# Transformer block: token attention, channel attention, top-2 mixture of experts

A Trainium2 kernel in raw Bass, and a series of changes to it. Each change is traced through the code, then its result is given.

The first stage walks eight batches through `schedule`, which every engine replays in the same order: normalisation two batches ahead, projections one batch ahead, attention on the current batch, channel attention one batch behind and routing two behind. Activation and DVE split the projected values into three bf16 parts in `QP`, SP stores them to the DRAM tensor `qs`, and DMAs load them back into the operands `OPA` and `OPB` that PE multiplies. Pool fills the constant buffers with memsets, all but `HALF`'s counted by `setup_pool`, and computes the inverse roots by `pow`. Semaphores such as `q_written`, `op_loaded` and `pre_free` count per batch, and their waits name the total that the work up to that point must have added. Two later stages run the routed experts and the final normalisation.

## The inputs

The reference program's inputs, by name, type and shape:

~~~text
L0_attn_x: float32 [8, 512, 256]
L0_attn_Wqk_t: float32 [256, 256]
L0_attn_Wv_t: float32 [256, 256]
L0_attn_Wo_t: float32 [256, 256]
L0_attn_tau_t: float32 [16, 1, 1]
L0_attn_Wqk_c: float32 [256, 256]
L0_attn_Wv_c: float32 [256, 256]
L0_attn_Wo_c: float32 [256, 256]
L0_attn_tau_c: float32 [8, 1, 1]
L0_attn_ln1_w: float32 [256]
L0_attn_ln1_b: float32 [256]
L0_attn_ln2_w: float32 [256]
L0_attn_ln2_b: float32 [256]
L0_attn_gamma1: float32 [256]
L0_attn_gamma2: float32 [256]
L0_ffn_w_router: float32 [256, 8]
L0_ffn_w1: float32 [8, 256, 1024]
L0_ffn_b1: float32 [8, 1024]
L0_ffn_w2: float32 [8, 1024, 256]
L0_ffn_b2: float32 [8, 256]
~~~

## The kernel

This version passes the check below. Parts that the changes do not touch are left out, as marked.

~~~python
import math
import struct
from contextlib import ExitStack
import numpy as np
import concourse.bass as bass
from concourse import mybir
B, N, D = 8, 512, 256
H, DH = 16, 16
CH, CDH = 8, 32
NE, HID = 8, 1024
EPS = 1e-5
P = 128
C = N // P
KC = D // P
TOK = B * N
SUB = 256
HALVES = SUB // P
SUBTILES = (2 * TOK + NE * (SUB - 1)) // SUB
PAIRS = 2 * TOK // (2 * SUB)
SINGLES = SUBTILES - 2 * PAIRS
NUNITS = PAIRS + SINGLES
BLOCKS = HALVES * SUBTILES
STEPS_E = TOK // SUB
VE = 2 * NE
ROW = D + 4
W1ROW = (D + 1) * HID // P
W2ROW = HID * D // P + D
GROUPS = H // 4
SETS = 2 * GROUPS
UNITS = 4 * SETS
KA = 102
PRE_USES, POST_USES = 7, 22
BANK = POST_USES // 2
LOADS = 16 * 11
STORES = 16 * (3 * KC + 1)
CONST = {}
_at = 0
for _name, _width in [("ident", P), ("lower", P), ("ones", P), ("neg_half", P), ("indicator", 2 * H),
                      ("iota8", 4 * NE), ("region", 4 * NE), ("token", B * C), ("steps", NE * STEPS_E),
                      ("before", VE * VE), ("regions", VE), ("expert_steps", VE), ("unit", SUBTILES),
                      ("offset", SUBTILES), ("single", 3 * SINGLES), ("lane", 1), ("lanes", HALVES),
# ... lines 42 to 44 left out
NCONST = _at
VEC = {}
# ... lines 47 to 51 left out
NVEC = _at
EARLY_AT = {9: ['norm1']}
PRE_AT = {0: ['xt0'], 1: ['xt1'], 2: ['qk0'], 3: ['qk1'], 7: ['sq'], 14: ['v0'], 15: ['v1']}
POST_AT = {2: ['residual'], 3: ['untok0'], 4: ['untok1', 'ontok'], 5: ['proj'], 7: ['x2t'], 8: ['qkc'], 9: ['gram', 'clear'], 10: ['dist'], 11: ['mix', 'weff'], 12: ['chan']}
LATE_AT = {1: ['z3t'], 2: ['logits'], 3: ['prefix']}
STEPS = [name for at in (EARLY_AT, PRE_AT, POST_AT, LATE_AT) for names in at.values() for name in names]
def schedule(eng, own):
    do = dict.fromkeys(STEPS + ["att", "att_end", "drain"], lambda *_: None)
    do.update(own)
    def body(b, par, att=True, early=False, pre=False, post=False, late=False, first=False):
        for pos in range(2 * SETS):
            if att:
                do["att"](b, par, pos, first)
            for flag, at, of, of_par in ((early, EARLY_AT, b + 2, par), (pre, PRE_AT, b + 1, 1 - par), (late, LATE_AT, b - 2, par),
                                         (post, POST_AT, b - 1, 1 - par)):
                for name in at.get(pos, []):
                    if flag:
                        do[name](of, of_par)
            if att:
                do["att_end"](b, par, pos, first)
    body(-2, 0, att=False, early=True)
    body(-1, 1, att=False, early=True, pre=True)
    body(0, 0, early=True, pre=True, first=True)
    body(1, 1, early=True, pre=True, post=True)
    with eng.Fori(0, B // 2 - 2) as lap:
        b = 2 * lap + 2
        body(b, 0, early=True, pre=True, post=True, late=True)
        body(b + 1, 1, early=True, pre=True, post=True, late=True)
    body(B - 2, 0, pre=True, post=True, late=True)
    body(B - 1, 1, post=True, late=True)
    do["drain"](B - 1, 1)
    body(B, 0, att=False, post=True, late=True)
    body(B + 1, 1, att=False, late=True)
def at_least(eng, sem, value):
    if not isinstance(value, int) or value > 0:
        eng.wait_ge(sem, value)
def wait_alone(eng, sem, value, spare):
    eng.wait_ge(sem, value)
    eng.sem_inc(spare, 1)
class Chain:
    def __init__(self, eng, sem, per):
        self.eng, self.sem, self.per, self.n, self.b = eng, sem, per, 0, 0
    def did(self, ins):
        ins.then_inc(self.sem, 1)
        self.n += 1
    def at(self, b):
        assert self.n in (0, self.per), (self.n, self.per)
        self.b, self.n = b, 0
    def wait(self, spare=None):
        self.eng.wait_ge(self.sem, self.b * self.per + self.n)
        if spare is not None:
            self.eng.sem_inc(spare, 1)
def program(nc, x, weights, vecs, consts, experts1, experts2, out):
    f32, bf16, i32, u32 = mybir.dt.float32, mybir.dt.bfloat16, mybir.dt.int32, mybir.dt.uint32
    ACT, ALU, AX = mybir.ActivationFunctionType, mybir.AluOpType, mybir.AxisListType
    ds = bass.ds
    IND = bass.IndirectOffsetOnAxis
    qs = nc.dram_tensor("q_parts", (KC, 3, DH, H // KC, N), bf16, kind="Internal").ap()
    ns = nc.dram_tensor("norm_parts", (3, H, N), bf16, kind="Internal").ap()
    rows = nc.dram_tensor("expert_rows", (NE * TOK, ROW), f32, kind="Internal").ap()
    ys = nc.dram_tensor("choice_rows", (2 * TOK + SUBTILES * SUB, D), f32, kind="Internal").ap()
    outer = ExitStack()
    with outer:
        def make(ctx):
            return (lambda n, s, d: ctx.enter_context(nc.sbuf_tensor(n, s, d)),
                    lambda n, s, d: ctx.enter_context(nc.psum_tensor(n, s, d)),
                    lambda n: ctx.enter_context(nc.semaphore(n)))
        sb, _, sem = make(outer)
        alone = sem("alone")
        X = sb("X", [P, B * C, D], f32)
        KT = sb("KT", [P, NCONST], f32)
        COUNT = sb("COUNT", [P, C + 1, NE], f32)
        RI = sb("RI", [P, SUBTILES, HALVES], i32)
        WI = sb("WI", [P, NUNITS], i32)
        OK = sb("OK", [P, SUBTILES, HALVES], f32)
        DUMP = sb("DUMP", [P, SUBTILES, HALVES], f32)
        FE = sb("FE", [P, SUBTILES], f32)
# ... lines 129 to 150 left out
        STATS = 2 * C
        mix = ExitStack()
        with mix:
            sb, pb, sem = make(mix)
            W = sb("W", [P, 6, KC, D], f32)
            wqk, wv, wo, wqkc, wvt, woc = range(6)
            VV = sb("VV", [P, NVEC], f32)
            MU = sb("MU", [P, B * C], f32)
            RS = sb("RS", [P, B * C], f32)
            ST = sb("ST", [P, C, 6], f32)
            MV = sb("MV", [P, C, 2], f32)
            SM = sb("SM", [P, 4, 2, C], f32)
            Z1 = sb("Z1", [P, C, D], f32)
            XT = sb("XT", [P, KC, N], f32)
            QF = sb("QF", [P, KC, N], f32)
            QR = sb("QR", [P, KC, N], f32)
            QP = sb("QP", [P, KC, 3, N], bf16)
            SQ = sb("SQ", [P, KC, N], f32)
            NF = sb("NF", [H, 2, N], f32)
            NP = sb("NP", [H, 3, N], bf16)
            OPA = sb("OPA", [KA, 2, 8 * N], bf16)
            OPB = sb("OPB", [KA, 2, 8 * N], bf16)
            VA = sb("VA", [P, 2, C, H, 32], f32)
            E = sb("E", [P, 2, 4, 2, N], f32)
            OT = sb("OT", [P, GROUPS, N], f32)
            ON = sb("ON", [P, C, D], f32)
            REC = sb("REC", [P, C, H], f32)
            OTN = sb("OTN", [P, KC, N], f32)
# ... lines 179 to 183 left out
            GS = sb("GS", [P, 2, P], f32)
            DG = sb("DG", [P, 2, P], f32)
            L = sb("L", [P, 2, CDH], f32)
            LX = sb("LX", [P, 2, CDH], f32)
            LS = sb("LS", [P, 4, 2], f32)
            AT = sb("AT", [P, 2, P], f32)
            MB = sb("MB", [P, KC, D], f32)
            WE = sb("WE", [P, KC, D], f32)
            PAY = sb("PAY", [P, C, ROW], f32)
            ZERO = sb("ZERO", [P, C * ROW], f32)
            LG = sb("LG", [P, C, NE], f32)
            PR = sb("PR", [P, C, NE], f32)
            R4 = sb("R4", [P, 3, C], f32)
            TOP = sb("TOP", [P, C, NE], f32)
            TI = sb("TI", [P, C, NE], u32)
            TF = sb("TF", [P, C, NE], f32)
            OH = sb("OH", [P, 3, C, NE], f32)
            PX = sb("PX", [P, 2, C, NE], f32)
            RK = sb("RK", [P, 3, C, NE], f32)
            SF = sb("SF", [P, 2, C], f32)
            SLOT = sb("SLOT", [P, 2, C], i32)
            PS = pb("PS", [P, 2, 2, N], f32)
            PO = pb("PO", [P, N], f32)
            PA = pb("PA", [P, N], f32)
            PB = pb("PB", [P, 2, N], f32)
# ... lines 209 to 211 left out
            x_loaded, v_loaded, w_loaded, x_rest = sem("x_loaded"), sem("v_loaded"), sem("w_loaded"), sem("x_rest")
            setup_done, setup_pool, early_links = sem("setup_done"), sem("setup_pool"), sem("early_links")
            pre_links, post_links = sem("pre_links"), sem("post_links")
            z1_ready, rs_ready = sem("z1_ready"), sem("rs_ready")
            qf_ready, sq_ready, qp_ready, np_ready = sem("qf_ready"), sem("sq_ready"), sem("qp_ready"), sem("np_ready")
            pre_full, pre_free = sem("pre_full"), sem("pre_free")
            post_full = sem("post_full")
            post_free = [sem("post_free0"), sem("post_free1")]
            q_written = sem("q_written")
            op_loaded = [sem(f"op_loaded{g}") for g in range(GROUPS)]
            s_full, e_ready, pv_done, po_read = sem("s_full"), sem("e_ready"), sem("pv_done"), sem("po_read")
            on_ready, otn_ready, z2_ready, x2t_ready = sem("on_ready"), sem("otn_ready"), sem("z2_ready"), sem("x2t_ready")
            qc_ready, dg_ready, l_ready, lx_ready, at_ready = (sem("qc_ready"), sem("dg_ready"), sem("l_ready"),
                                                              sem("lx_ready"), sem("at_ready"))
            mb_ready, we_ready, z3_ready, z3t_ready = sem("mb_ready"), sem("we_ready"), sem("z3_ready"), sem("z3t_ready")
            lg_ready, pr_ready, oh_ready, slot_ready = sem("lg_ready"), sem("pr_ready"), sem("oh_ready"), sem("slot_ready")
            table_links = sem("table_links")
            rows_clear, x1_ready, x1_links = sem("rows_clear"), sem("x1_ready"), sem("x1_links")
            half_ready = sem("half_ready")
            sent, rows_free = sem("sent"), sem("rows_free")
            HALF = sb("HALF", [P, 2, C], f32)
            WARM = sb("WARM", [P, C], f32)
            var1_ready, root1_ready = sem("var1_ready"), sem("root1_ready")
            var2_ready, root2_ready = sem("var2_ready"), sem("root2_ready")
            def emptied(eng, b, j):
                eng.wait_ge(post_free[j % 2], BANK * b + j // 2 + 2)
            def operand(tile, g):
                first = g % 2 * 4
                return tile[:, g // 2, :].rearrange("p (h n) -> p h n", h=H // KC)[:, first:first + 4]
            def load_keys(eng, g):
                a, first = operand(OPA, g), g % 2 * 4
                v = qs[g // 2].rearrange("k d h n -> (k d) h n")[:, first:first + 4]
                for at, parts in ((0, 3), (3, 2), (5, 1)):
                    eng.dma_start(a[DH * at:DH * (at + parts)], v[0:DH * parts]).then_inc(op_loaded[g], 16)
                eng.dma_start(a[6 * DH:6 * DH + 3], ns[:, 4 * g:4 * g + 4, :]).then_inc(op_loaded[g], 16)
            def load_queries(eng, g):
                o, first = operand(OPB, g), g % 2 * 4
                for at, part in ((5, 2), (4, 1), (3, 1), (2, 0), (1, 0), (0, 0)):
                    eng.dma_start(o[DH * at:DH * at + DH], qs[g // 2][part][:, first:first + 4]).then_inc(op_loaded[g], 16)
                eng.dma_start(o[6 * DH + 3:6 * DH + 6], ns[:, 4 * g:4 * g + 4, :]).then_inc(op_loaded[g], 16)
            def bank(b, j):
                if isinstance(b, int) and b == 0 and j in (1, 2):
                    return PB[:, j - 1, :]
                return PA[:, :]
            block = mix.enter_context(nc.Block())
            @block.sync
            def _(sp):
                xv = x.rearrange("(b p c) e -> b p c e", p=P, c=C)
                sp.dma_start(X[:, 0:C, :], xv[0]).then_inc(x_loaded, 16)
                sp.dma_start(VV[:, :], vecs).then_inc(v_loaded, 16)
                sp.dma_start(KT[:, :], consts).then_inc(v_loaded, 16)
                sp.dma_start(W[:, :, :, :], weights.rearrange("p (w k n) -> p w k n", w=6, k=KC)).then_inc(w_loaded, 16)
                for b in range(1, B):
                    sp.dma_start(X[:, C * b:C * b + C, :], xv[b]).then_inc(x_rest, 16)
                sp.wait_ge(setup_pool, 6)
                def store(b, m):
                    wait_alone(sp, qp_ready, KC * b + m + 1, alone)
                    for g in (2 * m, 2 * m + 1):
                        at_least(sp, op_loaded[g], LOADS * b)
                    for k in range(3):
                        sp.dma_start(qs[m][k].rearrange("d h n -> h d n"), QP[:, m, k, :]).then_inc(q_written, 16)
                def store_norms(b):
                    at_least(sp, np_ready, b + 1)
                    sp.dma_start(ns.rearrange("x h n -> h x n"), NP[:, :, :]).then_inc(q_written, 16)
                def load(b, m):
                    wait_alone(sp, q_written, STORES * (b + 1), alone)
                    at_least(sp, s_full, UNITS * b - UNITS // 2 * (1 - m))
                    for g in (2 * m, 2 * m + 1):
                        load_keys(sp, g)
                        if not (isinstance(b, int) and b == 0 and g == 0):
                            load_queries(sp, g)
                def att(b, par, pos, first):
                    if pos == 0:
                        load(b, 1)
                do = {"att": att}
                def clear(b, par):
                    at_least(sp, rows_free, b + 1)
                    sp.dma_start(rows.rearrange("(e b p r) f -> b p e (r f)", e=NE, b=B, p=P)[ds(b, 1)]
                                 .rearrange("a p e f -> (a p) e f"),
                                 ZERO[:, :].unsqueeze(1).to_broadcast([P, NE, C * ROW])).then_inc(rows_clear, 16)
                do["clear"] = clear
                def sq(b, par):
# ... lines 294 to 297 left out
                do["sq"] = sq
                schedule(sp, do)
            @block.gpsimd
            def _(pool):
                g = nc.gpsimd
                pool.sem_inc(rows_free, 1)
                two_ones = struct.unpack("<f", struct.pack("<I", 0x3F803F80))[0]
                g.memset(HALF[:, :, :], -0.5).then_inc(half_ready, 1)
                pool.wait_ge(half_ready, 1)
                g.memset(OPA[6 * DH:KA, :, :].bitcast(f32), two_ones).then_inc(setup_pool, 1)
                pool.wait_ge(setup_pool, 1)
                g.memset(AT[:, :, :], 0.0).then_inc(setup_pool, 1)
                g.memset(ZERO[:, :], 0.0).then_inc(setup_pool, 1)
                g.memset(COUNT[:, :, :], 0.0).then_inc(setup_pool, 1)
                def rest_of_setup():
                    pool.wait_ge(z1_ready, 1)
                    pool.wait_ge(setup_pool, 4)
                    g.memset(OPB[6 * DH:KA, :, :].bitcast(f32), two_ones).then_inc(setup_pool, 1)
                    pool.wait_ge(setup_pool, 5)
                    g.memset(VA[:, :, :, :, :], 1.0).then_inc(setup_pool, 1)
                do = {}
                def qk(m):
                    def step(b, par):
                        pool.wait_ge(qf_ready, KC * b + m + 1)
                        g.tensor_tensor(SQ[:, m, :], QF[:, m, :], QF[:, m, :], ALU.mult).then_inc(sq_ready, 1)
                    return step
                do["qk0"], do["qk1"] = qk(0), qk(1)
                def residual(b, par):
                    at_least(pool, z3_ready, b)
                    mus, rss = SM2[:, 4, :], SM2[:, 5, :]
                    pool.wait_ge(rs_ready, b + 1)
                    g.tensor_copy(mus, MU[:, ds(C * b, C)]).then_inc(x1_links, 1)
                    g.tensor_copy(rss, RS[:, ds(C * b, C)]).then_inc(x1_links, 1)
                    pool.wait_ge(x1_links, 2 * b + 2)
                    g.tensor_tensor(X1[:, :, :], X[:, ds(C * b, C), :], mus.unsqueeze(2).to_broadcast([P, C, D]), ALU.subtract
                                    ).then_inc(x1_ready, 1)
                    pool.wait_ge(x1_ready, 2 * b + 1)
                    g.tensor_tensor(X1[:, :, :], X1[:, :, :], rss.unsqueeze(2).to_broadcast([P, C, D]), ALU.mult
                                    ).then_inc(x1_ready, 1)
                do["residual"] = residual
                def prefix(b, par):
                    pool.wait_ge(rows_clear, 16 * (b + 1))
                    wait_alone(pool, slot_ready, b + 1, alone)
                    for c in range(C):
                        for k in range(2):
                            g.indirect_dma_start(out=rows, out_offset=IND(ap=SLOT[:, k, c:c + 1], axis=0),
                                                 in_=PAY[:, c, :], in_offset=None).then_inc(sent, 16)
                    pool.wait_ge(sent, 16 * 2 * C * (b + 1))
                    pool.sem_inc(rows_free, 1)
                do["prefix"] = prefix
                def norm1(b, par):
                    if isinstance(b, int) and b == 0:
                        pool.wait_ge(setup_pool, 4)
                    pool.wait_ge(var1_ready, b + 1)
                    g.tensor_tensor(SM[:, 3, :, :], SM[:, 0, :, :], HALF[:, 0:2, :], ALU.pow).then_inc(root1_ready, 1)
                    if isinstance(b, int) and b == 0:
                        rest_of_setup()
                do["norm1"] = norm1
                def root(b, n):
                    pool.wait_ge(var2_ready, 3 * b + n + 1)
                    g.tensor_tensor(SM2[:, 3, :], SM2[:, 0, :], HALF[:, 0, :], ALU.pow).then_inc(root2_ready, 1)
                def proj(b, par):
# ... lines 360 to 367 left out
            def _(act):
# ... lines 369 to 381 left out
                    def step(b, par):
                        take(b, k)
                        affine(XT[:, k, :], bank(b, k), vec("ln1_w")[:, k:k + 1], vec("ln1_b")[:, k:k + 1]).then_inc(pre_free, 1)
                    return step
                do["xt0"], do["xt1"] = xt(0), xt(1)
                def qk(m):
                    def step(b, par):
                        take(b, 2 + m)
                        at_least(act, sq_ready, KC * b)
                        at_least(act, qp_ready, KC * b)
                        at_least(act, q_written, STORES * b)
                        a.copy(QF[:, m, :], bank(b, 2 + m)).then_inc(qf_ready, 1)
                        a.copy(QP[:, m, 0, :], bank(b, 2 + m)).then_inc(pre_free, 1)
                    return step
                do["qk0"], do["qk1"] = qk(0), qk(1)
                def vv(i):
                    def step(b, par):
                        take(b, 5 + i)
                        at_least(act, pv_done, SETS * (b - 1))
                        if isinstance(b, int) and b == 0:
                            act.wait_ge(setup_pool, 6)
                        a.copy(VA[:, par, 2 * i:2 * i + 2, :, 0:DH],
                               PA[:, :].rearrange("p (c h d) -> p c h d", c=2, h=H)).then_inc(pre_free, 1)
                    return step
                do["v0"], do["v1"] = vv(0), vv(1)
                def sq(b, par):
                    if isinstance(b, int) and b == 0:
                        act.wait_ge(q_written, STORES)
                        act.wait_ge(setup_pool, 6)
                        load_queries(act, 0)
                do["sq"] = sq
                def ontok(b, par):
                    for m in range(KC):
                        a.copy(OTN[:, m, :], takep(b, 4 + m)).then_inc(post_free[m], 1)
                do["ontok"] = ontok
                def x2t(b, par):
# ... lines 418 to 435 left out
                do["z3t"] = z3t
                def att(b, par, pos, first):
                    s = pos // 2
                    if first and pos == 0:
                        act.wait_ge(setup_done, 1)
                    if pos % 2 == 0:
                        at_least(act, pv_done, SETS * b + s - 1)
                    for i in range(2):
                        h = 2 * (pos % 2) + i
                        u = 4 * s + h
                        act.wait_ge(s_full, UNITS * b + u + 1)
                        a.activation(E[:, s % 2, h, :, :], PS[:, u % 2, :, :], ACT.Exp,
                                     scale=vec("tau_t")[:, 4 * (s // 2) + h:4 * (s // 2) + h + 1]).then_inc(e_ready, 1)
                do["att"] = att
                def evacuate(b, g):
                    act.wait_ge(pv_done, SETS * b + 2 * g + 2)
                    if g == 0:
                        at_least(act, post_full, POST_USES * (b - 1) + C)
                    a.copy(OT[:, g, :], PO[:, :]).then_inc(po_read, 1)
                def att_end(b, par, pos, first):
                    if pos % 4 == 1:
                        if pos > 1:
                            evacuate(b, pos // 4 - 1)
                        elif not first:
                            evacuate(b - 1, GROUPS - 1)
                do["att_end"] = att_end
                do["drain"] = lambda b, par: evacuate(b, GROUPS - 1)
                def dist(b, par):
                    act.wait_ge(l_ready, b + 1)
                    for k in range(2):
                        a.activation(LX[:, k, :], L[:, k, :], ACT.Exp, bias=LS[:, 1, k:k + 1],
                                     accum_out=LS[:, 2, k:k + 1]).then_inc(lx_ready, 1)
                do["dist"] = dist
                def logits(b, par):
                    act.wait_ge(lg_ready, b + 1)
                    a.activation(PR[:, :, :], LG[:, :, :], ACT.Exp).then_inc(pr_ready, 1)
                do["logits"] = logits
                schedule(act, do)
            @block.vector
            def _(dve):
                v = nc.vector
                for bank in range(2):
                    dve.sem_inc(post_free[bank], 1)
                def scales():
                    dve.wait_ge(v_loaded, 32)
                    dve.wait_ge(w_loaded, 16)
                    v.tensor_scalar_mul(vec("tau_t"), vec("tau_t"), 2.0 / math.sqrt(DH))
                    v.tensor_scalar_mul(vec("tau_c"), vec("tau_c"), 2.0 / math.sqrt(N))
                    for k in range(KC):
# ... lines 485 to 487 left out
                    dve.wait_ge(setup_done, 1)
                    dve.wait_ge(setup_pool, 6)
                early = Chain(dve, early_links, 2 * C + 2)
                pre = Chain(dve, pre_links, 2 * KC + 3)
# ... lines 492 to 500 left out
                def norm1(b, par):
                    early.at(b)
                    if isinstance(b, int) and b == 0:
                        dve.wait_ge(x_loaded, 16)
                    if isinstance(b, int) and b == 1:
                        dve.wait_ge(x_rest, 16 * (B - 1))
                    var, r = SM[:, 0, :, :], SM[:, 3, :, :]
                    dve.sem_inc(alone, 1)
                    for c in range(C):
                        early.did(v.bn_stats(ST[:, c, :], X[:, ds(C * b + c, 1), :].rearrange("p a e -> p (a e)")))
                    early.wait(alone)
                    for c in range(C):
                        early.did(v.bn_aggr(MV[:, c, :], ST[:, c, :]))
                    early.wait()
                    early.did(v.tensor_scalar_add(var[:, 0, :], MV[:, :, 1], EPS))
                    v.tensor_scalar(var[:, 1, :], MV[:, :, 1], 1.0 + EPS, EPS * EPS, ALU.mult, ALU.add).then_inc(var1_ready, 1)
                    early.did(v.tensor_copy(MU[:, ds(C * b, C)], MV[:, :, 0]))
                    early.wait()
                    dve.wait_ge(root1_ready, b + 1)
                    at_least(dve, pre_full, PRE_USES * (b - 1) + 2)
                    for c in range(C):
                        i = v.tensor_scalar(Z1[:, c:c + 1, :], xs(b, c), MV[:, c, 0:1], r[:, 1, c:c + 1],
                                            ALU.subtract, ALU.mult)
                    i.then_inc(z1_ready, 1)
                    v.tensor_copy(RS[:, ds(C * b, C)], r[:, 0, :]).then_inc(rs_ready, 1)
                    if isinstance(b, int) and b == 0:
                        scales()
                do["norm1"] = norm1
                def qk(m):
                    def step(b, par):
                        if m == 0:
                            pre.at(b)
                        dve.wait_ge(pre_free, PRE_USES * b + 3 + m)
                        pre.did(v.tensor_tensor(QR[:, m, :], QF[:, m, :], QP[:, m, 0, :], ALU.subtract))
                        pre.wait()
                        pre.did(v.tensor_copy(QP[:, m, 1, :], QR[:, m, :]))
                        pre.wait()
                        v.tensor_tensor(QP[:, m, 2, :], QR[:, m, :], QP[:, m, 1, :], ALU.subtract).then_inc(qp_ready, 1)
                    return step
                do["qk0"], do["qk1"] = qk(0), qk(1)
# ... lines 541 to 552 left out
                def untok(half):
                    def step(b, par):
                        if half == 0:
                            post.at(b)
                        for c in (2 * half, 2 * half + 1):
                            ps = takep(b, c).rearrange("p (h e) -> p h e", e=32)
                            post.did(v.reciprocal(REC[:, c, :], ps[:, :, DH]))
                            post.wait()
                            v.tensor_tensor(ON[:, c, :].rearrange("p (h e) -> p h e", e=DH), ps[:, :, 0:DH],
                                            REC[:, c, :].unsqueeze(2).to_broadcast([P, H, DH]), ALU.mult).then_inc(post_free[c % 2], 1)
                    return step
                do["untok0"], do["untok1"] = untok(0), untok(1)
# ... lines 565 to 587 left out
                do["gram"] = gram
                def dist(b, par):
                    ps = takep(b, 13)[:, 0:2 * P].rearrange("p (k e) -> p k e", k=2)
                    for q in range(4):
                        r = slice(CDH * q, CDH * q + CDH)
                        i = v.tensor_tensor(L[r, :, :], ps[r, :, r], GS[r, :, r], ALU.add)
                        if q < 3:
                            post.did(i)
                    i.then_inc(post_free[1], 1)
                    emptied(dve, b, 13)
                    post.wait()
                    for k in range(2):
                        post.did(v.tensor_scalar_mul(L[:, k, :], L[:, k, :], vec("tau_c")[:, k:k + 1]))
                    post.wait()
                    post.did(v.reduce_max(LS[:, 0, :], L[:, :, :], AX.X))
                    post.wait()
                    v.tensor_scalar_mul(LS[:, 1, :], LS[:, 0, :], -1.0).then_inc(l_ready, 1)
# ... lines 605 to 635 left out
                def bc(ap):
                    return ap.unsqueeze(2).to_broadcast([P, C, NE])
                def logits(b, par):
                    post.b = b
                    ps = takep(b, 20)[:, 0:C * NE].rearrange("p (c e) -> p c e", e=NE)
# ... lines 641 to 644 left out
                    v.tensor_copy(PAY[:, :, D + 3], const("token").rearrange("p (b c) -> p b c", c=C)[:, ds(b, 1), :]
                                  .rearrange("p a c -> p (a c)")).then_inc(lg_ready, 1)
                    dve.wait_ge(pr_ready, b + 1)
                    post.did(v.reduce_sum(R4[:, 1, :], PR[:, :, :], AX.X))
# ... lines 649 to 693 left out
            def _(pe):
# ... lines 695 to 707 left out
                def pv(b, par, s, jc):
                    g, jp = s // 2, s % 2
                    if jc == 0:
# ... lines 711 to 713 left out
                        if jp == 0:
                            at_least(pe, po_read, GROUPS * b + g)
                    for h in range(4):
                        i = t.matmul(PO[32 * h:32 * h + 32, :], VA[:, par, 2 * jp + jc, 4 * g + h, :],
                                     E[:, s % 2, h, jc, :], start=(jp == 0 and jc == 0), stop=(jp == 1 and jc == 1))
                    if jc == 1:
                        i.then_inc(pv_done, 1)
                def att(b, par, pos, first):
                    s = pos // 2
                    m = s // (SETS // 2)
                    if pos % GROUPS == 0:
                        pe.wait_ge(op_loaded[pos // GROUPS], LOADS * (b + 1))
                    for i in range(2):
                        h = 2 * (pos % 2) + i
                        u = 4 * s + h
                        at_least(pe, e_ready, UNITS * b + u - 1)
                        hh = (4 * (s // 2) + h) % 8
                        for jc in range(2):
                            key = hh * N + (2 * (s % 2) + jc) * P
                            ins = t.matmul(PS[:, u % 2, jc, :], OPA[0:KA, m, key:key + P], OPB[0:KA, m, hh * N:hh * N + N],
                                           start=True, stop=True)
                        ins.then_inc(s_full, 1)
                do["att"] = att
                def att_end(b, par, pos, first):
                    if pos > 1:
                        pv(b, par, pos // 2 - 1, pos % 2)
                    elif not first:
                        pv(b - 1, 1 - par, SETS - 1, pos % 2)
# ... lines 742 to 747 left out
                    def step(b, par):
                        pe.wait_ge(z1_ready, b + 1)
                        ps = give(b, k)
                        for c in range(C):
                            i = t.transpose(ps[:, c * P:c * P + P], Z1[:, c, k * P:k * P + P], ident)
                        i.then_inc(pre_full, 1)
                    return step
                do["xt0"], do["xt1"] = xt(0), xt(1)
                def qk(m):
                    def step(b, par):
                        ps = give(b, 2 + m)
                        if isinstance(b, int) and b == 0:
                            pe.wait_ge(w_loaded, 16)
                        for k in range(KC):
                            i = t.matmul(ps[:, :], W[:, wqk, k, m * P:m * P + P], XT[:, k, :], start=(k == 0), stop=(k == KC - 1))
                        i.then_inc(pre_full, 1)
                    return step
# ... lines 765 to 773 left out
                    def step(b, par):
                        ps = give(b, 5 + i)
                        for c in range(2):
                            for k in range(KC):
                                cc = 2 * i + c
                                ins = t.matmul(ps[:, c * D:c * D + D], XT[:, k, cc * P:cc * P + P], W[:, wv, k, :],
                                               start=(k == 0), stop=(k == KC - 1))
                        ins.then_inc(pre_full, 1)
                    return step
                do["v0"], do["v1"] = vv(0), vv(1)
                def untok(half):
                    def step(b, par):
                        pe.wait_ge(po_read, GROUPS * (b + 1))
                        for c in (2 * half, 2 * half + 1):
                            ps = givep(b, c)
                            for g in range(GROUPS):
                                i = t.transpose(ps[:, g * P:g * P + P], OT[:, g, c * P:c * P + P], ident)
                            i.then_inc(post_full, 1)
                    return step
                do["untok0"], do["untok1"] = untok(0), untok(1)
                def ontok(b, par):
                    emptied(pe, b, 2)
                    emptied(pe, b, 3)
                    for m in range(KC):
                        ps = givep(b, 4 + m)
                        for c in range(C):
                            i = t.transpose(ps[:, c * P:c * P + P], ON[:, c, m * P:m * P + P], ident)
                        i.then_inc(post_full, 1)
# ... lines 802 to 840 left out
                do["gram"] = gram
                def dist(b, par):
                    pe.wait_ge(dg_ready, b + 1)
                    ps = givep(b, 13)
                    for k in range(2):
                        t.matmul(ps[:, k * P:k * P + P], DG[:, k, :], const("neg_half"), start=True, stop=False)
                        i = t.matmul(ps[:, k * P:k * P + P], const("neg_half"), DG[:, k, :], start=False, stop=True)
                    i.then_inc(post_full, 1)
# ... lines 849 to 876 left out
                do["z3t"] = z3t
                def logits(b, par):
                    emptied(pe, b, 18)
                    emptied(pe, b, 19)
                    ps = givep(b, 20)
                    for c in range(C):
                        for k in range(KC):
                            i = t.matmul(ps[:, c * NE:c * NE + NE], Z3T[:, k, c * P:c * P + P], vec("router")[:, k * NE:k * NE + NE],
                                         start=(k == 0), stop=(k == KC - 1))
                    i.then_inc(post_full, 1)
# ... lines 887 to 907 left out
def fill_tables(nc, dve, table_links, COUNT, const, free, tables):
    v, ALU, AX = nc.vector, mybir.AluOpType, mybir.AxisListType
    RI, WI, OK, DUMP, FE = tables
# ... lines 911 to 983 left out
def stage2(nc, make, tables, const, alone, rows, ys, experts1, experts2):
    f32, f32r, i32 = mybir.dt.float32, mybir.dt.float32r, mybir.dt.int32
    ACT, ALU = mybir.ActivationFunctionType, mybir.AluOpType
    IND = bass.IndirectOffsetOnAxis
    RI, WI, OK, DUMP, FE = tables
    HC = HID // P
    PIECES = 4
    PIECE = KC * HID // PIECES
    PIECE_ORDER = (0, 2, 1, 3)
    BANKS = 4
    WIDE = 2 * SUB
    TB = 2 * HALVES
    assert KC * HID == HC * D
    ctx = ExitStack()
    with ctx:
        sb, pb, sem = make(ctx)
        XG = sb("XG", [P, 2, TB, ROW], f32)
# ... lines 1001 to 1003 left out
        BW = sb("BW", [P, TB, D], f32)
        W1P = sb("W1P", [P, 2, KC * HID], f32r)
        W2P = sb("W2P", [P, 2, HC * D], f32r)
        XP = sb("XP", [P, 2, KC, WIDE], f32r)
        HP = sb("HP", [P, 2, HC * WIDE], f32r)
        Y = sb("Y", [P, 2, TB, D], f32)
        G = sb("G", [P, 2, TB], f32)
        NT = sb("NT", [P, 4, TB], f32)
        DI = sb("DI", [P, 2, TB], i32)
        PT = pb("PT", [P, KC, WIDE], f32)
        PH = pb("PH", [P, BANKS, WIDE], f32)
        PY = pb("PY", [P, TB, D], f32)
# ... lines 1016 to 1024 left out
        NOTES = 6
        block = ctx.enter_context(nc.Block())
        def turn_blocks(t):
            return sum(blocks_of(u) for u in range(t % 2, t + 1, 2))
        def piece(tile, q):
            return tile[:, q * PIECE:(q + 1) * PIECE]
        def region(part, j):
            return HP[:, part, j * WIDE:(j + 1) * WIDE]
        def chunks_per_group(t):
# ... lines 1034 to 1038 left out
        @block.sync
        def _(sp):
            for t in range(NUNITS):
                row = nc.sync.value_load(WI[0:1, t:t + 1], min_val=0, max_val=(NE - 1) * P)
                if t >= 2:
                    sp.wait_ge(b1_ready, t - 1)
                    sp.wait_ge(w1_lo, PIECES * (t - 1))
                sp.dma_start(WG1[:, t % 2, :], experts1[bass.ds(row, P), :]).then_inc(w1_loaded[t % 2], 16)
                if t >= 2:
                    sp.wait_ge(b2_ready, t - 1)
                    sp.wait_ge(w2_lo, PIECES * (t - 1))
                sp.dma_start(WG2[:, t % 2, :], experts2[bass.ds(row, P), :]).then_inc(w2_loaded[t % 2], 16)
        @block.gpsimd
        def _(pool):
            g = nc.gpsimd
            def gather_rows(t):
                if t >= 2:
                    pool.wait_ge(xt_full, t - 1)
                    pool.wait_ge(g_ready, t - 1)
                for i in range(blocks_of(t)):
                    b = first_block(t) + i
                    g.indirect_dma_start(out=XG[:, t % 2, i, :], out_offset=None, in_=rows,
                                         in_offset=IND(ap=RI[:, b // HALVES, b % HALVES:b % HALVES + 1], axis=0)
                                         ).then_inc(x_gathered[t % 2], 16)
            def send(t):
                pool.wait_ge(y_ready, first_block(t + 1))
                for i in range(blocks_of(t)):
                    g.indirect_dma_start(out=ys, out_offset=IND(ap=DI[:, t % 2, i:i + 1], axis=0),
                                         in_=Y[:, t % 2, i, :], in_offset=None).then_inc(y_sent[t % 2], 16)
            def weigh_bias(t):
                n = blocks_of(t)
                pool.wait_ge(g_ready, t + 1)
                pool.wait_ge(w2_loaded[t % 2], 16 * (t // 2 + 1))
                g.tensor_tensor(BW[:, 0:n, :], WG2[:, t % 2, HC * D:].unsqueeze(1).to_broadcast([P, n, D]),
                                G[:, t % 2, 0:n].unsqueeze(2).to_broadcast([P, n, D]), ALU.mult).then_inc(b2_ready, 1)
            gather_rows(0)
            gather_rows(1)
            for t in range(NUNITS):
                if t >= 1:
                    send(t - 1)
                weigh_bias(t)
                if t + 2 < NUNITS:
                    gather_rows(t + 2)
            send(NUNITS - 1)
            for r in range(2):
                pool.wait_ge(y_sent[r], 16 * turn_blocks(NUNITS - 1 - (NUNITS - 1 - r) % 2))
        @block.scalar
        def _(act):
# ... lines 1087 to 1180 left out
        def _(pe):
            m = nc.tensor
            terms = ((0, 0), (0, 1), (1, 0))
            def first(t):
                n, w = chunks_per_group(t), width(t)
                pe.wait_ge(x_lo, t + 1)
# ... lines 1187 to 1234 left out
def stage3(nc, make, X, rsqrt, ys, out):
    f32 = mybir.dt.float32
    ACT, ALU = mybir.ActivationFunctionType, mybir.AluOpType
    STEPS3 = B // 2
    CC = 2 * C
    ctx = ExitStack()
    with ctx:
        sb, pb, sem = make(ctx)
        YC = sb("YC", [P, 2, 2, 2, C * D], f32)
        S = sb("S", [P, 2, CC, D], f32)
        T = sb("T", [P, 2, CC, D], f32)
        O = sb("O", [P, 2, CC, D], f32)
        ST = sb("STF", [P, CC, 6], f32)
        MV = sb("MVF", [P, CC, 2], f32)
        SM = sb("SMF", [P, 3, CC], f32)
        R = sb("RF3", [P, 2, 2, CC], f32)
# ... lines 1251 to 1257 left out
        @block.sync
        def _(sp):
            for i in range(STEPS3):
                at_least(sp, summed, 2 * (i - 1))
                for h in range(2):
                    sp.dma_start(YC[:, i % 2, h, :, :], yv[2 * i + h]).then_inc(loaded[i % 2][h], 16)
        @block.gpsimd
        def _(pool):
            for i in range(STEPS3):
                at_least(pool, normed, CC * (i - 1))
                for h in range(2):
                    pool.wait_ge(loaded[i % 2][h], 16 * (i // 2 + 1))
                    y = YC[:, i % 2, h, :, :].rearrange("p k (c e) -> p k c e", c=C)
                    nc.gpsimd.tensor_tensor(S[:, i % 2, C * h:C * h + C, :], y[:, 0], y[:, 1], ALU.add).then_inc(summed, 1)
# ... lines 1272 to 1304 left out
        def _(act):
            def store(i):
                for h in range(2):
                    act.wait_ge(added, 2 * i + h + 1)
                    act.dma_start(ov[2 * i + h], O[:, i % 2, C * h:C * h + C, :].rearrange("p c e -> p (c e)")
                                  ).then_inc(stored[i % 2], 16)
            for i in range(STEPS3):
                act.wait_ge(scaled, i + 1)
                at_least(act, added, 2 * (i - 1))
                for c in range(CC):
                    nc.scalar.activation(T[:, i % 2, c, :], S[:, i % 2, c, :], ACT.Identity, scale=R[:, i % 2, 0, c:c + 1],
                                         bias=R[:, i % 2, 1, c:c + 1]).then_inc(normed, 1)
                if i > 0:
                    store(i - 1)
            store(STEPS3 - 1)
            for slot in range(2):
                act.wait_ge(stored[slot], 16 * STEPS3)
def constants():
# ... lines 1323 to 1332 left out
    put("iota8", np.tile(np.arange(NE), C))
    put("region", np.tile(np.arange(NE) * TOK, C))
    put("token", (np.arange(B)[None, :, None] * N + p[:, :, None] * C + np.arange(C)).reshape(P, -1))
    put("steps", np.tile(np.arange(STEPS_E) * SUB, NE))
# ... lines 1337 to 1347 left out
def kernel(**inputs):
# ... lines 1349 to 1376 left out
    aps = [nc.dram_tensor(k, v.shape, mybir.dt.from_np(v.dtype), kind="ExternalInput").ap() for k, v in arrays.items()]
    out = nc.dram_tensor("out", (TOK, D), mybir.dt.float32, kind="ExternalOutput").ap()
# ... lines 1379 to 1382 left out
~~~

## The check

Each version is built for the chip and then run in the instruction-level simulator with its race detector on. The run must end, and the outputs must be finite and agree with the reference within bounds. A version can fail by a data race (a PSUM bank conflict among them), a semaphore race, a deadlock, NaN or inf, wrong values, a read of memory that it has not written, or a refusal by the build. The simulator fills memory that was never written with NaN and refuses most reads of bytes that still belong to an earlier tile.

## Change 1, to the kernel above

~~~diff
--- before.py
+++ after.py
@@ -305,16 +305,15 @@
                 g.memset(HALF[:, :, :], -0.5).then_inc(half_ready, 1)
                 pool.wait_ge(half_ready, 1)
                 g.memset(OPA[6 * DH:KA, :, :].bitcast(f32), two_ones).then_inc(setup_pool, 1)
-                pool.wait_ge(setup_pool, 1)
-                g.memset(AT[:, :, :], 0.0).then_inc(setup_pool, 1)
-                g.memset(ZERO[:, :], 0.0).then_inc(setup_pool, 1)
-                g.memset(COUNT[:, :, :], 0.0).then_inc(setup_pool, 1)
                 def rest_of_setup():
                     pool.wait_ge(z1_ready, 1)
-                    pool.wait_ge(setup_pool, 4)
+                    pool.wait_ge(setup_pool, 1)
                     g.memset(OPB[6 * DH:KA, :, :].bitcast(f32), two_ones).then_inc(setup_pool, 1)
-                    pool.wait_ge(setup_pool, 5)
+                    pool.wait_ge(setup_pool, 2)
                     g.memset(VA[:, :, :, :, :], 1.0).then_inc(setup_pool, 1)
+                    g.memset(AT[:, :, :], 0.0).then_inc(setup_pool, 1)
+                    g.memset(ZERO[:, :], 0.0).then_inc(setup_pool, 1)
+                    g.memset(COUNT[:, :, :], 0.0).then_inc(setup_pool, 1)
                 do = {}
                 def qk(m):
                     def step(b, par):
@@ -347,7 +346,7 @@
                 do["prefix"] = prefix
                 def norm1(b, par):
                     if isinstance(b, int) and b == 0:
-                        pool.wait_ge(setup_pool, 4)
+                        pool.wait_ge(setup_pool, 1)
                     pool.wait_ge(var1_ready, b + 1)
                     g.tensor_tensor(SM[:, 3, :, :], SM[:, 0, :, :], HALF[:, 0:2, :], ALU.pow).then_inc(root1_ready, 1)
                     if isinstance(b, int) and b == 0:
~~~

The change moves the memsets of `AT`, `ZERO` and `COUNT` into `rest_of_setup`, behind those of `OPB` and `VA`, and lowers the waits on `setup_pool` to match. Two things are to be checked: whether each `setup_pool` threshold is reached by increments issued ahead of its wait, and whether every first use of `AT`, `ZERO` and `COUNT` comes after its memset has completed.

Before `schedule`, Pool issues one increment of `setup_pool`, from `OPA`'s memset, and `norm1(0)` waits for 1. The `pow` then gives `root1_ready`, and only afterwards is `rest_of_setup` called. Its `pool.wait_ge(z1_ready, 1)` needs DVE, which passes `dve.wait_ge(root1_ready, b + 1)` and increments `z1_ready` before it calls `scales`, where its own wait for 6 stands. The next waits are for 1 (`OPA`) and 2 (`OPA`, `OPB`); `VA`, `AT`, `ZERO` and `COUNT` then bring the count to 6. Each threshold is fed by memsets already issued.

Six memsets increment `setup_pool`, so 6 means that all have completed, in whatever order the last four finish; they write separate tensors. SP passes `sp.wait_ge(setup_pool, 6)` before `schedule`, hence before `clear` reads `ZERO`. DVE passes 6 inside its first step, and Activation passes it in `sq(0)`. PE's batch 0 attention waits for `op_loaded[0]`, fed by loads that SP and Activation issue after their waits. Channel attention with `AT` and routing with `COUNT` begin in later bodies.

Verdict: it passes the check.

Result: the version passed the check.

## Change 2, to the kernel above

~~~diff
--- before.py
+++ after.py
@@ -218,7 +218,7 @@
             post_full = sem("post_full")
             post_free = [sem("post_free0"), sem("post_free1")]
             q_written = sem("q_written")
-            op_loaded = [sem(f"op_loaded{g}") for g in range(GROUPS)]
+            op_loaded = [sem("op_loaded0"), sem("op_loaded1")]
             s_full, e_ready, pv_done, po_read = sem("s_full"), sem("e_ready"), sem("pv_done"), sem("po_read")
             on_ready, otn_ready, z2_ready, x2t_ready = sem("on_ready"), sem("otn_ready"), sem("z2_ready"), sem("x2t_ready")
             qc_ready, dg_ready, l_ready, lx_ready, at_ready = (sem("qc_ready"), sem("dg_ready"), sem("l_ready"),
@@ -235,20 +235,18 @@
             var2_ready, root2_ready = sem("var2_ready"), sem("root2_ready")
             def emptied(eng, b, j):
                 eng.wait_ge(post_free[j % 2], BANK * b + j // 2 + 2)
-            def operand(tile, g):
-                first = g % 2 * 4
-                return tile[:, g // 2, :].rearrange("p (h n) -> p h n", h=H // KC)[:, first:first + 4]
-            def load_keys(eng, g):
-                a, first = operand(OPA, g), g % 2 * 4
-                v = qs[g // 2].rearrange("k d h n -> (k d) h n")[:, first:first + 4]
+            def operand(tile, m):
+                return tile[:, m, :].rearrange("p (h n) -> p h n", h=H // KC)
+            def load_keys(eng, m):
+                a, v = operand(OPA, m), qs[m].rearrange("k d h n -> (k d) h n")
                 for at, parts in ((0, 3), (3, 2), (5, 1)):
-                    eng.dma_start(a[DH * at:DH * (at + parts)], v[0:DH * parts]).then_inc(op_loaded[g], 16)
-                eng.dma_start(a[6 * DH:6 * DH + 3], ns[:, 4 * g:4 * g + 4, :]).then_inc(op_loaded[g], 16)
-            def load_queries(eng, g):
-                o, first = operand(OPB, g), g % 2 * 4
+                    eng.dma_start(a[DH * at:DH * (at + parts)], v[0:DH * parts]).then_inc(op_loaded[m], 16)
+                eng.dma_start(a[6 * DH:6 * DH + 3], ns[:, 8 * m:8 * m + 8, :]).then_inc(op_loaded[m], 16)
+            def load_queries(eng, m):
+                o = operand(OPB, m)
                 for at, part in ((5, 2), (4, 1), (3, 1), (2, 0), (1, 0), (0, 0)):
-                    eng.dma_start(o[DH * at:DH * at + DH], qs[g // 2][part][:, first:first + 4]).then_inc(op_loaded[g], 16)
-                eng.dma_start(o[6 * DH + 3:6 * DH + 6], ns[:, 4 * g:4 * g + 4, :]).then_inc(op_loaded[g], 16)
+                    eng.dma_start(o[DH * at:DH * at + DH], qs[m][part]).then_inc(op_loaded[m], 16)
+                eng.dma_start(o[6 * DH + 3:6 * DH + 6], ns[:, 8 * m:8 * m + 8, :]).then_inc(op_loaded[m], 16)
             def bank(b, j):
                 if isinstance(b, int) and b == 0 and j in (1, 2):
                     return PB[:, j - 1, :]
@@ -266,8 +264,7 @@
                 sp.wait_ge(setup_pool, 6)
                 def store(b, m):
                     wait_alone(sp, qp_ready, KC * b + m + 1, alone)
-                    for g in (2 * m, 2 * m + 1):
-                        at_least(sp, op_loaded[g], LOADS * b)
+                    at_least(sp, op_loaded[m], LOADS * b)
                     for k in range(3):
                         sp.dma_start(qs[m][k].rearrange("d h n -> h d n"), QP[:, m, k, :]).then_inc(q_written, 16)
                 def store_norms(b):
@@ -276,10 +273,9 @@
                 def load(b, m):
                     wait_alone(sp, q_written, STORES * (b + 1), alone)
                     at_least(sp, s_full, UNITS * b - UNITS // 2 * (1 - m))
-                    for g in (2 * m, 2 * m + 1):
-                        load_keys(sp, g)
-                        if not (isinstance(b, int) and b == 0 and g == 0):
-                            load_queries(sp, g)
+                    load_keys(sp, m)
+                    if not (isinstance(b, int) and b == 0):
+                        load_queries(sp, m)
                 def att(b, par, pos, first):
                     if pos == 0:
                         load(b, 1)
@@ -347,7 +343,7 @@
                 do["prefix"] = prefix
                 def norm1(b, par):
                     if isinstance(b, int) and b == 0:
-                        pool.wait_ge(setup_pool, 4)
+                        pool.wait_ge(setup_pool, 1)
                     pool.wait_ge(var1_ready, b + 1)
                     g.tensor_tensor(SM[:, 3, :, :], SM[:, 0, :, :], HALF[:, 0:2, :], ALU.pow).then_inc(root1_ready, 1)
                     if isinstance(b, int) and b == 0:
@@ -408,7 +404,8 @@
                     if isinstance(b, int) and b == 0:
                         act.wait_ge(q_written, STORES)
                         act.wait_ge(setup_pool, 6)
-                        load_queries(act, 0)
+                        for m in range(KC):
+                            load_queries(act, m)
                 do["sq"] = sq
                 def ontok(b, par):
                     for m in range(KC):
@@ -721,8 +718,8 @@
                 def att(b, par, pos, first):
                     s = pos // 2
                     m = s // (SETS // 2)
-                    if pos % GROUPS == 0:
-                        pe.wait_ge(op_loaded[pos // GROUPS], LOADS * (b + 1))
+                    if pos % SETS == 0:
+                        pe.wait_ge(op_loaded[m], LOADS * (b + 1))
                     for i in range(2):
                         h = 2 * (pos % 2) + i
                         u = 4 * s + h
~~~

The change loads attention operands per half `m` with two `op_loaded` semaphores instead of per group with four, has Activation load all of batch 0's queries, and lowers `norm1`'s `setup_pool` wait. Two things are to be checked: whether each `op_loaded[m]` gains exactly `LOADS` per batch, including batch 0, and whether the Pool `pow` in `norm1` needs nothing from the memsets no longer waited for.

`load_keys(eng, m)` issues three transfers from `qs` and one from `ns`; `load_queries(eng, m)` issues six and one. That is 11 × 16 = 176 = `LOADS` on `op_loaded[m]`. For batch 0, `load` skips the queries of both halves, and Activation's `sq(0)` issues them in `for m in range(KC)`: 64 from SP plus 112 from Activation is again 176. PE waits where `pos % SETS == 0`: position 0 gives `m` 0, and position 8 gives `s` 4 and `m` 1. Before reloading, `load(b, m)` waits for `s_full` of `32 * b - 16 * (1 - m)`, which is past PE's use of that half. `store(b, m)` waits for `op_loaded[m]` of `LOADS * b`, so the earlier loads from `qs[m]` have finished. `operand` now spans all eight heads, matching `8 * m:8 * m + 8` and PE's index `hh * N`.

The `pow` reads `SM[:, 0]`, announced by `var1_ready`, and `HALF`, whose memset Pool has awaited through `half_ready`. It writes `SM[:, 3]`. `AT`, `ZERO` and `COUNT` are other tensors. `rest_of_setup` still waits for 4 and 5, and SP, DVE and Activation still wait for 6, so the buffers' users stay ordered.

Verdict: it passes the check.

Result: the version passed the check.

## Change 3, on top of change 2

~~~diff
--- before.py
+++ after.py
@@ -32,7 +32,7 @@
 PRE_USES, POST_USES = 7, 22
 BANK = POST_USES // 2
 LOADS = 16 * 11
-STORES = 16 * (3 * KC + 1)
+STORES = 16 * (H + 1)
 CONST = {}
 _at = 0
 for _name, _width in [("ident", P), ("lower", P), ("ones", P), ("neg_half", P), ("indicator", 2 * H),
@@ -301,16 +301,15 @@
                 g.memset(HALF[:, :, :], -0.5).then_inc(half_ready, 1)
                 pool.wait_ge(half_ready, 1)
                 g.memset(OPA[6 * DH:KA, :, :].bitcast(f32), two_ones).then_inc(setup_pool, 1)
-                pool.wait_ge(setup_pool, 1)
-                g.memset(AT[:, :, :], 0.0).then_inc(setup_pool, 1)
-                g.memset(ZERO[:, :], 0.0).then_inc(setup_pool, 1)
-                g.memset(COUNT[:, :, :], 0.0).then_inc(setup_pool, 1)
                 def rest_of_setup():
                     pool.wait_ge(z1_ready, 1)
-                    pool.wait_ge(setup_pool, 4)
+                    pool.wait_ge(setup_pool, 1)
                     g.memset(OPB[6 * DH:KA, :, :].bitcast(f32), two_ones).then_inc(setup_pool, 1)
-                    pool.wait_ge(setup_pool, 5)
+                    pool.wait_ge(setup_pool, 2)
                     g.memset(VA[:, :, :, :, :], 1.0).then_inc(setup_pool, 1)
+                    g.memset(AT[:, :, :], 0.0).then_inc(setup_pool, 1)
+                    g.memset(ZERO[:, :], 0.0).then_inc(setup_pool, 1)
+                    g.memset(COUNT[:, :, :], 0.0).then_inc(setup_pool, 1)
                 do = {}
                 def qk(m):
                     def step(b, par):
~~~

The change sets `STORES` to `16 * (H + 1)` and moves the memsets of `AT`, `ZERO` and `COUNT` into `rest_of_setup` with renumbered `setup_pool` waits. Two things are to be checked: whether the memsets of `AT`, `ZERO` and `COUNT` complete before those buffers are first used, and whether `store` and `store_norms` together add exactly `STORES` to `q_written` per batch.

`OPA`'s memset brings `setup_pool` to 1, `rest_of_setup` waits for 1 and 2, and `VA`, `AT`, `ZERO` and `COUNT` bring it to 6. SP waits for 6 before `schedule`, DVE in `scales`, Activation in `sq(0)`. `norm1(0)` asks only for 1. The memsets come in time.

`store` issues `for k in range(3)` for each of two halves and `store_norms` adds one transfer: 7 × 16 = 112 per batch. `STORES` is now 16 × 17 = 272. In `body(-1, 1)` at position 7, Activation's `sq(0)` waits for 272. SP cannot add batch 1's stores, which belong to `sq` at position 7 of `body(0, 0)`, because `load(0, 0)` in `sq(0)` already waits for `STORES * (b + 1)`, also 272. `q_written` stays at 112.

Activation, parked, never reaches `v0` and `v1` of batch 0, whose copies increment `pre_free`. PE cannot go on to batch 1's projections, and DVE's `qk0` for batch 1 waits for `pre_free` of 7 + 3 = 10, whose missing increments are Activation's. No engine is left to move.

Verdict: it deadlocks.

Result: the version deadlocked.

~~~text
DeadlockException: Deadlock detected!
simulate(): machine quiescent with 52 timeline(s) still parked — deadlock:
  core 0 I-1910: parked on SemWait { wait: SyncWait { sync_type: semaphore, id: 117, ant_name: Some("pre_free"), wait_mode: sem_ge_imm, wait_value: Some(10), wait_reg: None }, receive_overhead_ns: 7 }
  core 0 I-1912: parked on DeviceAcquire { device: Engine { engine: DVE, component: WAIT_STAGE }, role: OTHER, parts: DeviceParts { mask: 65535, mode: 0 } }
  core 0 I-1914: parked on DeviceAcquire { device: Engine { engine: DVE, component: WAIT_STAGE }, role: OTHER, parts: DeviceParts { mask: 65535, mode: 0 } }
  core 0 I-1916: parked on DeviceAcquire { device: Engine { engine: DVE, component: WAIT_STAGE }, role: OTHER, parts: DeviceParts { mask: 65535, mode: 0 } }
[cut]
~~~

## Change 4, on top of change 1

~~~diff
--- before.py
+++ after.py
@@ -346,7 +346,7 @@
                 do["prefix"] = prefix
                 def norm1(b, par):
                     if isinstance(b, int) and b == 0:
-                        pool.wait_ge(setup_pool, 1)
+                        pool.wait_ge(setup_pool, 4)
                     pool.wait_ge(var1_ready, b + 1)
                     g.tensor_tensor(SM[:, 3, :, :], SM[:, 0, :, :], HALF[:, 0:2, :], ALU.pow).then_inc(root1_ready, 1)
                     if isinstance(b, int) and b == 0:
~~~

The change raises the Pool engine's wait on `setup_pool` in `norm1` for batch 0 from 1 to 4. Two things are to be checked: whether `HALF` and `SM` are ready when the `pow` in `norm1` reads them, and whether `setup_pool` can reach 4 through increments that do not themselves depend on this wait being passed.

`HALF` is filled by the memset that increments `half_ready`, and Pool executes `pool.wait_ge(half_ready, 1)` before going on. `SM[:, 0, :, :]` is written by DVE, which signals `var1_ready`; Pool waits for that directly before the `pow`. Both inputs are ready without the raised wait.

In the version it starts from, six memsets increment `setup_pool`. Only `OPA`'s stands ahead of `schedule`. The other five, for `OPB`, `VA`, `AT`, `ZERO` and `COUNT`, are all inside `rest_of_setup`, and no other printed line increments the semaphore. `norm1(0)` calls `rest_of_setup()` after the `pow`, which comes after `pool.wait_ge(setup_pool, 4)`.

So Pool waits at count 1 for 4, while the increments 2 to 6 lie behind that wait in its own program. The `pow` is not issued and `root1_ready` stays at 0. DVE stops at `dve.wait_ge(root1_ready, b + 1)` and does not give `z1_ready`; PE stops in `xt0` at `pe.wait_ge(z1_ready, b + 1)`. SP holds at `sp.wait_ge(setup_pool, 6)`. Nothing outside the circle adds to `setup_pool`.

Verdict: it deadlocks.

Result: the version deadlocked.

~~~text
DeadlockException: Deadlock detected!
simulate(): machine quiescent with 32 timeline(s) still parked — deadlock:
  core 0 I-1990: parked on SemWait { wait: SyncWait { sync_type: semaphore, id: 155, ant_name: Some("root1_ready"), wait_mode: sem_ge_imm, wait_value: Some(1), wait_reg: None }, receive_overhead_ns: 7 }
  core 0 I-1991: parked on DeviceAcquire { device: Engine { engine: DVE, component: WAIT_STAGE }, role: OTHER, parts: DeviceParts { mask: 65535, mode: 0 } }
  core 0 I-1992: parked on DeviceAcquire { device: Engine { engine: DVE, component: WAIT_STAGE }, role: OTHER, parts: DeviceParts { mask: 65535, mode: 0 } }
  core 0 I-1993: parked on DeviceAcquire { device: Engine { engine: DVE, component: WAIT_STAGE }, role: OTHER, parts: DeviceParts { mask: 65535, mode: 0 } }
[cut]
~~~

## Change 5, on top of change 2

~~~diff
--- before.py
+++ after.py
@@ -32,7 +32,7 @@
 PRE_USES, POST_USES = 7, 22
 BANK = POST_USES // 2
 LOADS = 16 * 11
-STORES = 16 * (3 * KC + 1)
+STORES = 16 * (H + 1)
 CONST = {}
 _at = 0
 for _name, _width in [("ident", P), ("lower", P), ("ones", P), ("neg_half", P), ("indicator", 2 * H),
@@ -265,8 +265,9 @@
                 def store(b, m):
                     wait_alone(sp, qp_ready, KC * b + m + 1, alone)
                     at_least(sp, op_loaded[m], LOADS * b)
-                    for k in range(3):
-                        sp.dma_start(qs[m][k].rearrange("d h n -> h d n"), QP[:, m, k, :]).then_inc(q_written, 16)
+                    for h in range(H // KC):
+                        sp.dma_start(qs[m][:, :, h, :].rearrange("x d n -> d x n"), QP[DH * h:DH * h + DH, m, :, :]
+                                     ).then_inc(q_written, 16)
                 def store_norms(b):
                     at_least(sp, np_ready, b + 1)
                     sp.dma_start(ns.rearrange("x h n -> h x n"), NP[:, :, :]).then_inc(q_written, 16)
@@ -301,16 +302,15 @@
                 g.memset(HALF[:, :, :], -0.5).then_inc(half_ready, 1)
                 pool.wait_ge(half_ready, 1)
                 g.memset(OPA[6 * DH:KA, :, :].bitcast(f32), two_ones).then_inc(setup_pool, 1)
-                pool.wait_ge(setup_pool, 1)
-                g.memset(AT[:, :, :], 0.0).then_inc(setup_pool, 1)
-                g.memset(ZERO[:, :], 0.0).then_inc(setup_pool, 1)
-                g.memset(COUNT[:, :, :], 0.0).then_inc(setup_pool, 1)
                 def rest_of_setup():
                     pool.wait_ge(z1_ready, 1)
-                    pool.wait_ge(setup_pool, 4)
+                    pool.wait_ge(setup_pool, 1)
                     g.memset(OPB[6 * DH:KA, :, :].bitcast(f32), two_ones).then_inc(setup_pool, 1)
-                    pool.wait_ge(setup_pool, 5)
+                    pool.wait_ge(setup_pool, 2)
                     g.memset(VA[:, :, :, :, :], 1.0).then_inc(setup_pool, 1)
+                    g.memset(AT[:, :, :], 0.0).then_inc(setup_pool, 1)
+                    g.memset(ZERO[:, :], 0.0).then_inc(setup_pool, 1)
+                    g.memset(COUNT[:, :, :], 0.0).then_inc(setup_pool, 1)
                 do = {}
                 def qk(m):
                     def step(b, par):
~~~

The change stores `QP` to `qs` one head at a time, sets `STORES` to `16 * (H + 1)`, and moves three memsets into `rest_of_setup`. Two things are to be checked: whether the per-head stores put every element of `QP` where `load_keys` and `load_queries` expect it while adding `STORES` to `q_written` per batch, and whether `AT`, `ZERO` and `COUNT` are filled before use.

In the version it starts from, `qs[m][k]` viewed as `h d n` takes `QP[:, m, k, :]`, so partition 16`h` + `d` goes to head `h`, row `d`. The new transfer moves `QP[DH * h:DH * h + DH, m, :, :]`, shape 16 × 3 × 512, into `qs[m][:, :, h, :]` viewed as `d x n`: the same partition, part and column reach the same element. `h` runs over `H // KC` = 8, covering all 128 partitions. All three parts exist by then, since `qp_ready` is on the write of part 2, behind the waits for parts 0 and 1. Two halves give 16 transfers and `store_norms` one: 17 × 16 = 272 = `16 * (H + 1)`. Activation's `STORES * b` therefore covers every read of `QP` by earlier batches.

`setup_pool` counts `OPA` as 1, which `norm1(0)` and `rest_of_setup` await, `OPB` as 2, and reaches 6 with `VA`, `AT`, `ZERO` and `COUNT`. SP needs 6 before `schedule`, so before `clear` reads `ZERO`. DVE needs 6 in `scales`, within its first step, ahead of any channel attention or routing, where `AT` and `COUNT` belong.

Verdict: it passes the check.

Result: the version passed the check.

## Change 6, on top of change 5

~~~diff
--- before.py
+++ after.py
@@ -32,7 +32,7 @@
 PRE_USES, POST_USES = 7, 22
 BANK = POST_USES // 2
 LOADS = 16 * 11
-STORES = 16 * (H + 1)
+STORES = 16 * (3 * KC + 1)
 CONST = {}
 _at = 0
 for _name, _width in [("ident", P), ("lower", P), ("ones", P), ("neg_half", P), ("indicator", 2 * H),
@@ -265,9 +265,8 @@
                 def store(b, m):
                     wait_alone(sp, qp_ready, KC * b + m + 1, alone)
                     at_least(sp, op_loaded[m], LOADS * b)
-                    for h in range(H // KC):
-                        sp.dma_start(qs[m][:, :, h, :].rearrange("x d n -> d x n"), QP[DH * h:DH * h + DH, m, :, :]
-                                     ).then_inc(q_written, 16)
+                    for k in range(3):
+                        sp.dma_start(qs[m][k].rearrange("d h n -> h d n"), QP[:, m, k, :]).then_inc(q_written, 16)
                 def store_norms(b):
                     at_least(sp, np_ready, b + 1)
                     sp.dma_start(ns.rearrange("x h n -> h x n"), NP[:, :, :]).then_inc(q_written, 16)
~~~

The change returns `store` to one transfer per part `k` of `QP`, in place of one per head, and sets `STORES` back to `16 * (3 * KC + 1)`. Two things are to be checked: whether `store` and `store_norms` together add exactly `STORES` to `q_written` per batch, and whether the per-part transfers fill `qs` in the layout that `load_keys` and `load_queries` read.

`store` issues three transfers for each of `KC` = 2 halves, and `store_norms` issues one. Each adds 16 to `q_written`, so a batch adds 7 × 16 = 112, and `16 * (3 * KC + 1)` is 112. `load` waits for `STORES * (b + 1)`, the total through batch `b`. Activation's `qk` waits for `STORES * b` before it rewrites `QP`, so every earlier batch's store has finished reading. Batch `b`'s own stores cannot fill that count for `qk0`, because they wait for `qp_ready`, which DVE gives after that step's copies; `qk1` repeats a wait that has already passed.

`QP[:, m, k, :]` has 128 partitions of 512 columns. The destination `qs[m][k]` has shape `(DH, H // KC, N)` and is viewed as `h d n`, 8 × 16 × 512, so partition 16`h` + `d` lands at row `d`, head `h`. `k` covers all three parts. `load_keys` joins `k` and `d` into 48 rows with all eight heads, and `load_queries` reads `qs[m][part]` as 16 rows by eight heads. Both index `qs` as it was filled, and `qp_ready` stands for all three parts.

Verdict: it passes the check.

Result: the version passed the check.

## Change 7, on top of change 5

~~~diff
--- before.py
+++ after.py
@@ -32,7 +32,7 @@
 PRE_USES, POST_USES = 7, 22
 BANK = POST_USES // 2
 LOADS = 16 * 11
-STORES = 16 * (H + 1)
+STORES = 16 * (3 * KC + 1)
 CONST = {}
 _at = 0
 for _name, _width in [("ident", P), ("lower", P), ("ones", P), ("neg_half", P), ("indicator", 2 * H),
~~~

The change sets `STORES` to `16 * (3 * KC + 1)` and leaves the per-head transfers in `store` as they are. Two things are to be checked: whether `q_written` reaching `STORES * (b + 1)` means that all of batch `b`'s stores to `qs` and `ns` have landed before they are loaded, and whether Activation's wait for `STORES * b` protects `QP` from being overwritten early.

`store` issues `H // KC` = 8 transfers for each half, and `store_norms` adds one: 17 × 16 = 272 increments of `q_written` per batch. `STORES` is 7 × 16 = 112. Activation's `sq(0)` runs `act.wait_ge(q_written, STORES)` and then `load_queries` for both halves, reading every head of `qs` and all of `ns`. Seven transfers' worth of increments lets it through, with ten or more transfers possibly still open. Which ones have landed is not fixed: the Trainium skill's page "DMA: Bandwidth & Descriptors" states that completion is not in order per issuing engine, and that increments of transfers sharing a semaphore mix. The value 112 can come from different sets of SP's stores, so the wait proves nothing about the bytes loaded. That is a semaphore race, harmful on the chip as well.

The guard on `QP` has too low a count in the same way. For `b` = 1, `STORES * b` is 112 against the 272 of batch 0, so the wait before `a.copy(QP[:, m, 0, :], bank(b, 2 + m))` does not by itself cover every store. That copy belongs to `body(0, 0)`; `sq(0)` in `body(-1, 1)` comes first.

Verdict: it fails with a semaphore race.

Result: the version failed with a semaphore race.

~~~text
SemaphoreRace: Activation (I-850) waits for semaphore $121 q_written >= 112, which can be met by SP (I-66) (incremented it to 16), SP (I-67) (incremented it to 32), SP (I-68) (incremented it to 48), SP (I-69) (incremented it to 64), SP (I-70) (incremented it to 80), SP (I-71) (incremented it to 96), SP (I-72) (incremented it to 112) and also by SP (I-71) (incremented it to 96), SP (I-72) (incremented it to 112), SP (I-73) (incremented it to 128), SP (I-76) (incremented it to 144), SP (I-77) (incremented it to 160), SP (I-78) (incremented it to 176), SP (I-79) (incremented it to 192): on hardware the wait may pass after either.
~~~

## Change 8, to the kernel above

~~~diff
--- before.py
+++ after.py
@@ -347,7 +347,7 @@
                 do["prefix"] = prefix
                 def norm1(b, par):
                     if isinstance(b, int) and b == 0:
-                        pool.wait_ge(setup_pool, 4)
+                        pool.wait_ge(setup_pool, 1)
                     pool.wait_ge(var1_ready, b + 1)
                     g.tensor_tensor(SM[:, 3, :, :], SM[:, 0, :, :], HALF[:, 0:2, :], ALU.pow).then_inc(root1_ready, 1)
                     if isinstance(b, int) and b == 0:
~~~

The change lowers the Pool engine's wait on `setup_pool` in `norm1` for batch 0 from 4 to 1. Two things are to be checked: whether the `pow` in `norm1` touches only data that is complete without the memsets of `AT`, `ZERO` and `COUNT`, and whether the later `setup_pool` waits still order those memsets before their buffers are used.

The `pow` reads `SM[:, 0, :, :]` and `HALF[:, 0:2, :]` and writes `SM[:, 3, :, :]`. DVE signals the first through `var1_ready`, awaited on the line before. `HALF` comes from Pool's memset with `half_ready`, which Pool awaits before any other memset. `AT`, `ZERO` and `COUNT` are separate tensors. The count 1 belongs to `OPA`'s memset, already awaited before `AT`'s is issued, so the lowered wait passes at once and nothing the `pow` touches depends on 4.

`rest_of_setup` keeps `pool.wait_ge(setup_pool, 4)`, which stands for `OPA`, `AT`, `ZERO` and `COUNT`, before `OPB`, and waits for 5 before `VA` makes 6. The first four are issued without any wait on DVE or PE; `OPB` and `VA` follow `pool.wait_ge(z1_ready, 1)`, which DVE meets before its own wait for 6. SP waits for 6 before `schedule`, so `clear` reads a filled `ZERO`. DVE waits for 6 in `scales` inside `norm1(0)`, and Activation in `sq(0)`. Channel attention with `AT` and routing with `COUNT` run in later bodies, behind these waits.

Verdict: it passes the check.

Result: the version passed the check.
